# A change to a kernel

A Trainium2 kernel in raw Bass. Each change is traced through the code before it is run; then its result is given, and at the end why.

## The inputs

From the reference program:

~~~python
kernel_name = 'mk_rec_standalone_d1_rec_r8_857b22'
~~~

The reference program's inputs, by name, type and shape:

~~~text
r_x: int32 [1024, 100]
L0_rec_W1: float32 [256, 5000]
L0_rec_b1: float32 [256]
L0_rec_W2: float32 [625, 256]
L0_rec_b2: float32 [625]
~~~

## The kernel

This version passes the check below.

~~~python
import concourse.bass as bass
import concourse.mybir as mybir
from contextlib import ExitStack
BATCH, IDS, N_IDS, D, CLASSES = 1024, 100, 5000, 256, 625
P = 128
LO = 128
LO_BITS = 7
HI = -(-N_IDS // LO)
TILE = 128
TILES = BATCH // TILE
BANK = 512
D_HALVES = D // P
CUT = min(CLASSES, BANK)
HOT_ROWS = 32
HOT_SLOTS = 4
HOT_STEPS = TILE // HOT_ROWS
COUNT_ROWS = 16
COUNT_SLOTS = 2
COUNT_STEPS = TILE // COUNT_ROWS
ROWS_PER_BANK = COUNT_ROWS // 2
CHUNKS = 10
CHUNK_HI = HI // CHUNKS
PE_CHUNKS = 2
STAGES = 3
HI_BEFORE = [11, 20, 28, 34]
HI_BEFORE_FIRST = [2 * CHUNK_HI, 4 * CHUNK_HI, 7 * CHUNK_HI, 10 * CHUNK_HI]
assert HOT_STEPS == HOT_SLOTS and 2 * len(HI_BEFORE) == COUNT_STEPS
assert CHUNK_HI * CHUNKS == HI and CHUNK_HI * D == 2 * BANK and ROWS_PER_BANK * HI <= BANK
def recommender(nc, ids, w1, b1, w2, b2, out):
    f32, f32r, bf16, i32 = mybir.dt.float32, mybir.dt.float32r, mybir.dt.bfloat16, mybir.dt.int32
    ALU, ACT = mybir.AluOpType, mybir.ActivationFunctionType
    with ExitStack() as ctx:
        def sb(name, shape, dt):
            return ctx.enter_context(nc.sbuf_tensor(name, shape, dt))
        def sem(name):
            return ctx.enter_context(nc.semaphore(name))
        ids_i = sb("ids_i", [IDS, BATCH], i32)
        lows_i = sb("lows_i", [IDS, BATCH], i32)
        wrap = lows_i[:, :].bitcast(f32)
        lows = sb("lows", [IDS, BATCH, 2], bf16)
        highs = sb("highs", [IDS, BATCH, 2], bf16)
        digit = sb("digit", [P, LO], bf16)
        hot = sb("hot", [IDS, HOT_SLOTS, HOT_ROWS, LO + HI], bf16)
        bits = sb("bits", [P, 2, HI, TILE], f32r)
        w_stage = sb("w_stage", [P, STAGES, CHUNK_HI, D], f32)
        w_parts = sb("w_parts", [P, HI, 2, D], f32r)
        w2_s = sb("w2_s", [P, D_HALVES, CLASSES], f32)
        b1_s = sb("b1_s", [P, D_HALVES], f32)
        b2_s = sb("b2_s", [P, CLASSES], f32)
        ident = sb("ident", [P, P], f32)
        neg_ident = sb("neg_ident", [P, P], f32r)
        h_high = sb("h_high", [TILE, D], f32)
        h = sb("h", [TILE, D], f32)
        hT = sb("hT", [P, D_HALVES, TILE], f32)
        y = sb("y", [TILE, CLASSES], f32)
        counts = ctx.enter_context(nc.psum_tensor("counts", [P, COUNT_SLOTS, 2, BANK], f32))
        acc = ctx.enter_context(nc.psum_tensor("acc", [TILE, 2 * BANK], f32))
        fin = ctx.enter_context(nc.psum_tensor("fin", [P, 2 * BANK], f32))
        diffs = [acc, fin]
        hT_psum = fin[:, BANK + 128:BANK + 128 + D].rearrange("p (c b) -> p c b", c=D_HALVES)
        ids_landed = [sem(f"ids_landed{n}") for n in range(3)]
        small_landed = sem("small_landed")
        w_landed = [sem(f"w_landed{s}") for s in range(STAGES)]
        const_made = sem("const_made")
        vec_chain = sem("vec_chain")
        digits_int = sem("digits_int")
        digits_ready = sem("digits_ready")
        w_high_ready = sem("w_high_ready")
        neg_ident_ready = sem("neg_ident_ready")
        w_diff = sem("w_diff")
        w_low_pe = sem("w_low_pe")
        w_low_dve = sem("w_low_dve")
        hot_ready = sem("hot_ready")
        counted = sem("counted")
        bits_ready = sem("bits_ready")
        acc_ready = sem("acc_ready")
        h_high_ready = sem("h_high_ready")
        h_ready = sem("h_ready")
        hT_in_psum = sem("hT_in_psum")
        hT_ready = sem("hT_ready")
        fin_ready = sem("fin_ready")
        y_ready = sem("y_ready")
        y_stored = sem("y_stored")
        pieces = [(0, TILE), (TILE, 2 * TILE), (2 * TILE, BATCH)]
        def turns(eng, first, last, turn, **how):
            with eng.Fori(0, (last - first + 1) // 2) as pair:
                turn(pair * 2 + first, 1, **how)
                turn(pair * 2 + first + 1, 0, **how)
        block = ctx.enter_context(nc.Block())
        @block.sync
        def _(sp):
            for c in range(CHUNKS):
                if c < len(pieces):
                    lo, hi = pieces[c]
                    sp.dma_start(ids_i[:, lo:hi], ids[:, lo:hi]).then_inc(ids_landed[c], 16)
                if c >= STAGES:
                    before = c - STAGES
                    if before < PE_CHUNKS:
                        sp.wait_ge(w_diff, before + 1)
                    else:
                        sp.wait_ge(w_low_dve, before - PE_CHUNKS + 1)
                sp.dma_start(w_stage[:, c % STAGES], w1[:, c * CHUNK_HI:(c + 1) * CHUNK_HI, :])\
                    .then_inc(w_landed[c % STAGES], 16)
            with sp.Fori(0, TILES) as t:
                sp.wait_ge(y_ready, t + 1)
                sp.dma_start(out[bass.ds(t * TILE, TILE), :], y[:, :]).then_inc(y_stored, 16)
            sp.wait_ge(y_stored, 16 * TILES)
        @block.gpsimd
        def _(pool):
            nc.gpsimd.iota(digit[:, :], pattern=[[1, LO]], base=0, channel_multiplier=0,
                           allow_small_or_imprecise_dtypes=True).then_inc(const_made, 1)
            nc.gpsimd.memset(ident[:, :], 0.0).then_inc(const_made, 1)
            pool.wait_ge(const_made, 2)
            nc.gpsimd.affine_select(out=ident[:, :], in_=ident[:, :], compare_op=ALU.not_equal, fill=1.0,
                                    base=0, pattern=[[-1, P]], channel_multiplier=1).then_inc(const_made, 1)
        @block.vector
        def _(dve):
            def cut(t, part):
                rows = bass.ds(t * TILE, TILE)
                x, low = ids_i[:, rows], lows_i[:, rows]
                if part == 0:
                    nc.vector.tensor_scalar(wrap[:, rows], x, 0.0, float(N_IDS + 1), ALU.is_lt, ALU.mult)\
                        .then_inc(vec_chain, 1)
                elif part == 1:
                    dve.wait_ge(vec_chain, 3 * t + 1)
                    nc.vector.tensor_tensor(x, x, wrap[:, rows], ALU.add).then_inc(vec_chain, 1)
                elif part == 2:
                    dve.wait_ge(vec_chain, 3 * t + 2)
                    nc.vector.tensor_scalar(low, x, LO - 1, None, ALU.bitwise_and).then_inc(vec_chain, 1)
                else:
                    dve.wait_ge(vec_chain, 3 * t + 3)
                    nc.vector.tensor_scalar(x, x, LO_BITS, None, ALU.arith_shift_right).then_inc(digits_int, 1)
            def one_hot(t, step):
                rows = bass.ds(t * TILE + step * HOT_ROWS, HOT_ROWS)
                for digits, at, n in ((lows, 0, LO), (highs, LO, HI)):
                    last = nc.vector.tensor_tensor(
                        hot[:, step, :, at:at + n].rearrange("m b (v w) -> m b v w", w=2),
                        digits[:, rows, :].unsqueeze(2).broadcast_to([IDS, HOT_ROWS, n // 2, 2]),
                        digit[0:IDS, 0:n].rearrange("m (v w) -> m v w", w=2).unsqueeze(1)
                        .broadcast_to([IDS, HOT_ROWS, n // 2, 2]), ALU.is_equal)
                last.then_inc(hot_ready, 1)
            def one_hot_again(t, step):
                dve.wait_ge(counted, (t - 1) * COUNT_STEPS + (step + 1) * (COUNT_STEPS // HOT_STEPS))
                if step == 0:
                    dve.wait_ge(digits_ready, t + 1)
                one_hot(t, step)
            def split_low(c):
                ks = slice(c * CHUNK_HI, (c + 1) * CHUNK_HI)
                dve.wait_ge(w_high_ready, c + 1)
                nc.vector.tensor_tensor(w_parts[:, ks, 1, :], w_stage[:, c % STAGES],
                                        w_parts[:, ks, 0, :].bitcast(f32), ALU.subtract)\
                    .then_inc(w_low_dve, 1)
            def add_halves(t, half, first):
                dve.wait_ge(h_high_ready, t + 1)
                if not first:
                    dve.wait_ge(hT_in_psum, t)
                nc.vector.tensor_tensor(h[:, :], acc[:, half * BANK + D:half * BANK + 2 * D], h_high[:, :], ALU.add)\
                    .then_inc(h_ready, 1)
            def finish(t, first):
                dve.wait_ge(fin_ready, t + 1)
                if not first:
                    dve.wait_ge(y_stored, t * 16)
                nc.vector.tensor_tensor(y[:, :], fin[:, 0:CLASSES], b2_s[:, :], ALU.add)\
                    .then_inc(y_ready, 1)
            def turn(t, half, hots=True, cuts=True, first=False):
                for step in range(HOT_STEPS):
                    if hots and cuts:
                        if step < 3:
                            cut(t + 3, step)
                        if step == 2:
                            cut(t + 3, 3)
                    if hots:
                        one_hot_again(t + 2, step)
                    if step == 1:
                        add_halves(t, half, first)
                finish(t, first)
            dve.wait_ge(ids_landed[0], 16)
            for part in range(4):
                cut(0, part)
            dve.wait_ge(const_made, 1)
            dve.wait_ge(digits_ready, 1)
            one_hot(0, 0)
            dve.wait_ge(ids_landed[1], 16)
            cut(1, 0)
            one_hot(0, 1)
            cut(1, 1)
            one_hot(0, 2)
            cut(1, 2)
            cut(1, 3)
            one_hot(0, 3)
            dve.wait_ge(ids_landed[2], 16)
            c = PE_CHUNKS
            for step in range(HOT_STEPS):
                one_hot_again(1, step)
                if step < 3:
                    cut(2, step)
                for _ in range((2, 3, 3, 0)[step]):
                    split_low(c)
                    c += 1
                if step == 2:
                    cut(2, 3)
            dve.wait_ge(small_landed, 3 * 16)
            turn(0, 0, first=True)
            turns(dve, 1, TILES - 4, turn)
            turn(TILES - 3, 1, cuts=False)
            turn(TILES - 2, 0, hots=False)
            turn(TILES - 1, 1, hots=False)
        @block.scalar
        def _(act):
            act.dma_start(w2_s[:, :, :], w2).then_inc(small_landed, 16)
            act.dma_start(b1_s[:, :], b1).then_inc(small_landed, 16)
            act.dma_start(b2_s[:, :], b2.broadcast_to([P, CLASSES])).then_inc(small_landed, 16)
            def widen(t):
                rows = bass.ds(t * TILE, TILE)
                act.wait_ge(digits_int, t + 1)
                for src, dst in ((lows_i, lows), (ids_i, highs)):
                    last = nc.scalar.activation(
                        dst[:, rows, :], src[:, rows].unsqueeze(2).broadcast_to([IDS, TILE, 2]), ACT.Copy)
                last.then_inc(digits_ready, 1)
            def split_high(c):
                act.wait_ge(w_landed[c % STAGES], 16 * (c // STAGES + 1))
                nc.scalar.activation(w_parts[:, c * CHUNK_HI:(c + 1) * CHUNK_HI, 0, :], w_stage[:, c % STAGES],
                                     ACT.Copy).then_inc(w_high_ready, 1)
            def take_low(c):
                act.wait_ge(w_diff, c + 1)
                nc.scalar.activation(w_parts[:, c * CHUNK_HI:(c + 1) * CHUNK_HI, 1, :],
                                     diffs[c % 2][:, :].rearrange("p (k d) -> p k d", d=D), ACT.Copy)\
                    .then_inc(w_low_pe, 1)
            def to_bits(t, half, step, fresh=False):
                rows = bits[:, half, :, step * COUNT_ROWS:(step + 1) * COUNT_ROWS]
                act.wait_ge(counted, t * COUNT_STEPS + step + 1)
                if step == 0 and not fresh:
                    act.wait_ge(acc_ready, t - 1)
                nc.scalar.activation(
                    rows.rearrange("p k (x b) -> p x b k", x=2),
                    counts[:, step % COUNT_SLOTS, :, 0:ROWS_PER_BANK * HI]
                    .rearrange("p x (b k) -> p x b k", k=HI), ACT.Sign).then_inc(bits_ready, 1)
            def take_high(t, half, first):
                act.wait_ge(acc_ready, t + 1)
                if not first:
                    act.wait_ge(h_ready, t)
                nc.scalar.activation(h_high[:, :], acc[:, half * BANK:half * BANK + D], ACT.Copy).then_inc(h_high_ready, 1)
            def take_hT(t, first):
                act.wait_ge(hT_in_psum, t + 1)
                if not first:
                    act.wait_ge(fin_ready, t)
                for c in range(D_HALVES):
                    last = nc.scalar.activation(hT[:, c, :], hT_psum[:, c, :], ACT.Identity, bias=b1_s[:, c:c + 1])
                last.then_inc(hT_ready, 1)
            def turn(t, half, bits_too=True, widen_too=True, first=False):
                take_high(t, half, first)
                for step in range(COUNT_STEPS):
                    if bits_too:
                        to_bits(t + 2, half, step)
                    if step == 1:
                        take_hT(t, first)
                    if bits_too and widen_too and step == 3:
                        widen(t + 3)
            act.wait_ge(const_made, 3)
            nc.scalar.activation(neg_ident[:, :], ident[:, :], ACT.Copy, scale=-1.0).then_inc(neg_ident_ready, 1)
            widen(0)
            split_high(0)
            split_high(1)
            split_high(2)
            for n in range(COUNT_STEPS // 2):
                to_bits(0, 0, 2 * n, fresh=True)
                to_bits(0, 0, 2 * n + 1, fresh=True)
                if n == 0:
                    take_low(0)
                if n == 1:
                    widen(1)
                if n == 2:
                    take_low(1)
                    split_high(3)
            split_high(4)
            split_high(5)
            for step in range(COUNT_STEPS):
                to_bits(1, 1, step, fresh=True)
                if step < 4:
                    split_high(step + 6)
                if step == 5:
                    widen(2)
            act.wait_ge(small_landed, 3 * 16)
            turn(0, 0, first=True)
            turns(act, 1, TILES - 4, turn)
            turn(TILES - 3, 1, widen_too=False)
            turn(TILES - 2, 0, bits_too=False)
            turn(TILES - 1, 1, bits_too=False)
        @block.tensor
        def _(pe):
            def count(t, step, first=False):
                if step % (HOT_ROWS // COUNT_ROWS) == 0:
                    pe.wait_ge(hot_ready, t * HOT_STEPS + step // (HOT_ROWS // COUNT_ROWS) + 1)
                if not (first and step < COUNT_SLOTS):
                    pe.wait_ge(bits_ready, t * COUNT_STEPS + step - COUNT_SLOTS + 1)
                for r in range(COUNT_ROWS):
                    row = step * COUNT_ROWS + r
                    digits = hot[:, row // HOT_ROWS, row % HOT_ROWS, :]
                    at = (r % ROWS_PER_BANK) * HI
                    last = nc.tensor.matmul(counts[:, step % COUNT_SLOTS, r // ROWS_PER_BANK, at:at + HI],
                                            digits[:, 0:LO], digits[:, LO:LO + HI], start=True, stop=True)
                last.then_inc(counted, 1)
            def first_layer(t, half, lo, hi, first=False, fresh=False):
                if lo == 0:
                    pe.wait_ge(bits_ready, (t + 1) * COUNT_STEPS)
                    if not fresh:
                        pe.wait_ge(h_ready, t - 1)
                for k in range(lo, hi):
                    if first and k % CHUNK_HI == 0:
                        c = k // CHUNK_HI
                        if c < PE_CHUNKS:
                            pe.wait_ge(w_low_pe, PE_CHUNKS)
                        else:
                            pe.wait_ge(w_low_dve, c - PE_CHUNKS + 1)
                    last = nc.tensor.matmul(acc[:, half * BANK:(half + 1) * BANK], bits[:, half, k, :],
                                            w_parts[:, k].rearrange("p x d -> p (x d)"),
                                            start=(k == 0), stop=(k == HI - 1))
                if hi == HI:
                    last.then_inc(acc_ready, 1)
            def transpose_h(t):
                pe.wait_ge(h_ready, t + 1)
                for c in range(D_HALVES):
                    last = nc.tensor.transpose(hT_psum[:, c, :], h[:, c * P:(c + 1) * P], ident[:, :])
                last.then_inc(hT_in_psum, 1)
            def second_layer(t, first=False):
                pe.wait_ge(hT_ready, t + 1)
                if not first:
                    pe.wait_ge(y_ready, t)
                for lo, hi in ((0, CUT), (CUT, CLASSES)):
                    for c in range(D_HALVES):
                        last = nc.tensor.matmul(fin[:, lo:hi], hT[:, c, :], w2_s[:, c, lo:hi],
                                                start=(c == 0), stop=(c == D_HALVES - 1))
                last.then_inc(fin_ready, 1)
            def turn(t, half, count_too=True, first=False):
                done = 0
                for n, before in enumerate(HI_BEFORE):
                    first_layer(t + 1, 1 - half, done, before, fresh=first)
                    done = before
                    if count_too:
                        count(t + 2, 2 * n)
                        count(t + 2, 2 * n + 1)
                    if n == 0:
                        transpose_h(t)
                    if n == 1 and count_too:
                        second_layer(t, first)
                first_layer(t + 1, 1 - half, done, HI)
                if not count_too:
                    second_layer(t)
            def subtract_high(c):
                pe.wait_ge(w_high_ready, c + 1)
                if c >= 2:
                    pe.wait_ge(w_low_pe, c - 1)
                per_bank = CHUNK_HI // 2
                for bank in range(2):
                    ks = slice(bank * per_bank, (bank + 1) * per_bank)
                    to = diffs[c % 2][:, bank * BANK:(bank + 1) * BANK]
                    nc.tensor.matmul(to, ident[:, :], w_stage[:, c % STAGES, ks].rearrange("p k d -> p (k d)"),
                                     start=True, stop=False)
                    last = nc.tensor.matmul(to, neg_ident[:, :], w_parts[:, c * CHUNK_HI:(c + 1) * CHUNK_HI, 0, :]
                                            [:, ks, :], start=False, stop=True)
                last.then_inc(w_diff, 1)
            pe.wait_ge(const_made, 3)
            pe.wait_ge(neg_ident_ready, 1)
            for n in range(COUNT_STEPS // 2):
                if n < PE_CHUNKS:
                    subtract_high(n)
                count(0, 2 * n, first=True)
                count(0, 2 * n + 1, first=True)
            done = 0
            for n, before in enumerate(HI_BEFORE_FIRST):
                first_layer(0, 0, done, before, first=True, fresh=True)
                done = before
                count(1, 2 * n)
                count(1, 2 * n + 1)
            pe.wait_ge(small_landed, 3 * 16)
            turn(0, 0, first=True)
            turns(pe, 1, TILES - 4, turn)
            turn(TILES - 3, 1)
            turn(TILES - 2, 0, count_too=False)
            transpose_h(TILES - 1)
            second_layer(TILES - 1)
def kernel(r_x, L0_rec_W1, L0_rec_b1, L0_rec_W2, L0_rec_b2):
    import numpy as np
    import concourse.bacc as bacc
    from concourse.bass_utils import run_bass_kernel_spmd
    w1 = np.zeros((HI * LO, D), np.float32)
    w1[:N_IDS] = np.asarray(L0_rec_W1).T
    arrays = {
        "ids": np.ascontiguousarray(np.asarray(r_x).T),
        "w1": np.ascontiguousarray(w1.reshape(HI, LO, D).transpose(1, 0, 2)),
        "b1": np.ascontiguousarray(np.asarray(L0_rec_b1).reshape(D_HALVES, P).T),
        "w2": np.ascontiguousarray(np.asarray(L0_rec_W2).T.reshape(D_HALVES, P, CLASSES).transpose(1, 0, 2)),
        "b2": np.ascontiguousarray(np.asarray(L0_rec_b2).reshape(1, CLASSES)),
    }
    nc = bacc.Bacc("TRN2", target_bir_lowering=False, num_devices=1)
    drams = [nc.dram_tensor(name, a.shape, mybir.dt.from_np(a.dtype), kind="ExternalInput").ap()
             for name, a in arrays.items()]
    out = nc.dram_tensor("out", (BATCH, CLASSES), mybir.dt.float32, kind="ExternalOutput").ap()
    recommender(nc, *drams, out)
    return run_bass_kernel_spmd(nc, [arrays], core_ids=[0]).results[0]["out"]
~~~

## The check

Each version is built for the chip and then run in the instruction-level simulator with its race detector on. The run must end, and the outputs must be finite and agree with the reference within bounds. A version can fail by a data race, a semaphore race, a deadlock, NaN or inf, wrong values, a read of memory that it has not written, or a refusal by the build. The simulator fills memory that was never written with NaN and refuses most reads of bytes that still belong to an earlier tile.

## Change 1, to the kernel above

~~~diff
--- before.py
+++ after.py
@@ -173,7 +173,8 @@
                         one_hot_again(t + 2, step)
                     if step == 1:
                         add_halves(t, half, first)
-                finish(t, first)
+                if hots:
+                    finish(t, first)
             dve.wait_ge(ids_landed[0], 16)
             for part in range(4):
                 cut(0, part)
@@ -203,8 +204,10 @@
             turn(0, 0, first=True)
             turns(dve, 1, TILES - 4, turn)
             turn(TILES - 3, 1, cuts=False)
-            turn(TILES - 2, 0, hots=False)
-            turn(TILES - 1, 1, hots=False)
+            add_halves(TILES - 2, 0, first=False)
+            add_halves(TILES - 1, 1, first=False)
+            finish(TILES - 2, first=False)
+            finish(TILES - 1, first=False)
         @block.scalar
         def _(act):
             act.dma_start(w2_s[:, :, :], w2).then_inc(small_landed, 16)
~~~

### Trace

1. The hunks in order.
   - Hunk 1: in DVE `turn`, `finish(t, first)` now runs only under `if hots:`. It touches `fin`, `y`, `y_ready`, `fin_ready` and `y_stored`.
   - Hunk 2: the last two DVE turns become `add_halves(6, 0)`, `add_halves(7, 1)`, `finish(6)`, `finish(7)`. These touch `acc`, `h_high`, `h`, `fin`, `y`, `h_ready` and `y_ready`.

2. Hunk 1. Turn 0, the looped turns 1..4 and turn 5 (`cuts=False`) all keep `hots=True`, so each still ends in `finish`. With finish(5), `y_ready` reaches 6. The guard skips nothing by itself, because no caller passes `hots=False` any more.

3. Are the counts whole? `add_halves` runs for t = 0..7, so `h_ready` ends at 8. `finish` runs for t = 0..7, so `y_ready` ends at 8. SP waits for `t + 1` up to 8 and gets it. The half arguments also match: tile 6 uses acc bank 0 and tile 7 bank 1, as in the removed turns.

4. Can the new order deadlock?
   - add_halves(6) needs `h_high_ready >= 7` and `hT_in_psum >= 6`, and makes `h_ready` 7.
   - PE turn(6) runs first_layer(7) (`bits_ready >= 64`, `h_ready >= 6`), then transpose_h(6) at `h_ready >= 7`, which gives `hT_in_psum` 7. The remaining first-layer matmuls give `acc_ready` 8.
   - ACT runs take_hT(6), then take_high(7) at `acc_ready >= 8` and `h_ready >= 7`, giving `h_high_ready` 8.
   - add_halves(7) therefore passes with no need of finish(6), and `h_ready` becomes 8.
   - PE second_layer(6) needs `hT_ready >= 7` and `y_ready >= 6`; both hold, so `fin_ready` becomes 7. finish(6) passes with `y_stored >= 96` and makes `y_ready` 7.
   - second_layer(7) needs `hT_ready >= 8` and `y_ready >= 7`. It makes `fin_ready` 8, and finish(7) follows. No cycle exists.

5. Buffers `h` and `h_high`. add_halves(7) overwrites `h` after `hT_in_psum >= 7`, when the transposes of tile 6 have read it. take_high(7) overwrites `h_high` after `h_ready >= 7`, once add_halves(6) has read it. The read of acc bank 1 follows `acc_ready` 8 through `h_high_ready`, and no later first layer writes it. Those accesses are ordered.

6. Buffers `hT` and `y`. take_hT(7) waits for `fin_ready >= 7`, so second_layer(6) has finished with `hT`. finish(7) waits for `y_stored >= 112`, so the store of tile 6 has read `y`. Both close.

7. PSUM tensor `fin` has two banks. finish(t) reads `fin[:, 0:CLASSES]`, which is columns 0..624; columns 512..624 are in bank 1. `hT_psum` is `fin[:, BANK + 128:BANK + 128 + D]`, columns 640..895, also in bank 1. The bytes are disjoint, yet bank and partitions are the same. What keeps transpose_h(7) away from finish(6)?

8. transpose_h(7) has one wait, `pe.wait_ge(h_ready, t + 1)`, here 8. For a middle trip, say t = 3, `h_ready` 4 comes from add_halves(3), which DVE issues after finish(2), so the wait covers that read of `fin`. In the removed tail, add_halves(7) likewise stood behind finish(6). Now `h_ready` 8 comes from add_halves(7), ahead of finish(6), so it says nothing about that read. `y_ready >= 7` is waited for only in second_layer(7), after the transposes.

9. Do they meet in time? PE issues transpose_h(7) directly behind second_layer(6). finish(6) starts on `fin_ready` 7, raised by that layer's last matmul. `acc_ready` 8 was raised before second_layer(6), so take_high(7) and add_halves(7) can run beneath its eight-tile-wide work, that is, its four fp32 matmuls. The "eight-tile-wide" wording is wrong; it is four matmuls. PE then writes columns 640..895 of bank 1 while DVE reads columns 0..624. The Trainium skill's PSUM page states that a TensorE write and a VectorE read in one bank and quadrant collide even at disjoint columns, and that the hardware does not arbitrate.

10. Another pair has lost its order too. take_hT(7) on ACT waits for `hT_in_psum >= 8` and `fin_ready >= 7`, neither of which follows finish(6). ACT can read bank 1 while DVE reads it.

11. Weighing: counts, progress, shapes and values hold. The first fault is the unordered PE write in transpose_h(7) against the DVE read in finish(6), on bank 1 of `fin`. ACT's read comes second. The forecast is a failure as a PSUM bank conflict.

Verdict before the run: it fails with a data race (chance of passing: 5 in 100).

### Result

The version failed with a data race.

~~~text
PsumBankConflict: PSUM bank conflict (core 0): DVE READ(fin) and the earlier PE WRITE(fin) both use PSUM bank 7, partitions 0-31, and nothing orders them: the earlier instruction is PE instruction #1396 and engine DVE is only synchronized with PE instructions through #1394.
Prior Instruction I-1931 :  PE Matmult out=[dt.float32@fin_set+768:[[1024, 128], [1, 128]]] in=[dt.float32@ident_set:[[128, 128], [1, 128]], dt.float32@h_set+128:[[256, 128], [1, 128]]] start_tensor_calc=True stop_tensor_calc=True is_transpose=True tile_size=(128, 128) tile_position=(0, 0)  update:S[hT_in_psum]++1
Current Instruction I-420 : DVE TensorTensor wait:S[y_stored]>=96 out=[dt.float32@y_set:[[625, 128], [1, 625]]] in=[dt.float32@fin_set:[[1024, 128], [1, 625]], dt.float32@b2_s_set:[[625, 128], [1, 625]]] op=AluOpType.add  update:S[y_ready]++1
~~~

## Trying a fix

Steps 8 and 9 found this. The Matmult at `fin_set+768` is `transpose_h(7)` with c = 1; the TensorTensor waiting for `y_stored` >= 96 is finish(6). Bank 7 is the second bank of `fin`. PE needs `y_ready` >= 7 before those transposes.

~~~diff
--- before.py
+++ after.py
@@ -381,4 +381,5 @@
             turn(TILES - 3, 1)
             turn(TILES - 2, 0, count_too=False)
+            pe.wait_ge(y_ready, TILES - 1)
             transpose_h(TILES - 1)
             second_layer(TILES - 1)
~~~

The wait holds both transposes of tile 7 behind finish(6), and take_hT(7) follows through `hT_in_psum` 8, so ACT's read is ordered too. No cycle arises: finish(6) needs `fin_ready` 7 from second_layer(6), already issued, and add_halves(7) needs `acc_ready` 8 and `hT_in_psum` 7, both raised earlier. The count 7 is reached by finish(6). The remaining risk is a hidden second fault, which the other waits make small. Chance of passing: 95 in 100.

The patched version passed the check.

The run confirms the forecast: the patched version passes, with no second fault behind the first; it was not run on a chip. The wait cures the fault and keeps the reordered DVE tail. It gives up the overlap of `transpose_h(7)` with `finish(6)` and leaves `second_layer(7)` a redundant wait for the same count. No other place needs mending: earlier tiles keep `finish(t - 1)` ahead of `add_halves(t)`.

## Why change 1 failed

The Trainium skill's PSUM page gives the rule: a TensorE write and a VectorE read in one bank and quadrant collide even at disjoint columns, without arbitration. Before the change, DVE program order protected these lines: `add_halves(7)` gave `h_ready` 8 only behind `finish(6)`, so the transposes' wait covered that read. A chip would be harmed when the two overlap in time (not run).

The trace in hindsight. The trace's forecast was right, and steps 7 and 8 decided it. One statement is too wide: step 8 says `y_ready >= 7` "is waited for only in second_layer(7)". SP also waits for 7, in `sp.wait_ge(y_ready, t + 1)` at t = 6; only among PE's waits was `second_layer(7)` the one. The finding stands. Step 9's "eight-tile-wide" was corrected there to four matmuls. Step 10's pair, `take_hT(7)` against `finish(6)`, is not named by the message; the code supports it, and the patched version orders it, since `hT_in_psum` 8 now follows PE's wait for `y_ready` 7.

To carry over. When a change reorders instructions on one engine, check for each semaphore increment that moved ahead of a PSUM access whether another engine's instruction that waits on it, directly or through further semaphores, reads or writes the same bank and quadrant, even at disjoint columns, and whether any other wait still orders the two.
